# Attention recommender: streamed first-iteration start-up, padding-only zero fills, and final-weight reduction spread over two slots per stream

A Trainium2 kernel in raw Bass, reviewed for correctness before it was run.

## The reference

~~~python
import numpy as np
import jax
import jax.numpy as jnp
def _softmax(x, axis=-1):
    return jax.nn.softmax(x, axis=axis)
def _gelu(x):
    return jax.nn.gelu(x, approximate=True)
def _silu(x):
    return jax.nn.silu(x)
def _sigmoid(x):
    return jax.nn.sigmoid(x)
def _layernorm(x, axis=-1, eps=1e-05):
    m = jnp.mean(x, axis=axis, keepdims=True)
    v = jnp.var(x, axis=axis, keepdims=True)
    return (x - m) / jnp.sqrt(v + eps)
def _scatter_add(tgt, idx, src, axis=0):
    return tgt.at[idx].add(src)
def _segment_sum(src, seg, n):
    return jax.ops.segment_sum(src, seg, n)
kernel_name = 'mk_rec_standalone_d1_rec_r8_655b7a'
def setup_inputs(seed: int=0):
    np.random.seed(seed)
    _w = jnp.asarray
    def _rec_inputs():
        import jax
        import jax.numpy as jnp
        _rk = jax.random.key(seed)
        r_x = jax.random.randint(jax.random.fold_in(_rk, 1), (2048, 24), 0, 1000, jnp.int32)
        return r_x
    r_x = _rec_inputs()
    def _L0_rec_setup():
        import jax, jax.numpy as jnp
        import numpy as np
        FIELD_DIMS = [1000] * 24
        OFFSETS = np.concatenate([[0], np.cumsum(FIELD_DIMS)[:-1]]).astype(np.int64)
        NUM_FIELDS = len(FIELD_DIMS)
        EMBED_DIM = 128
        N_ATT_LAYERS = 3
        N_HEADS = 2
        key = jax.random.key(seed)
        ks = jax.random.split(key, 10)
        B = 2048
        F, E = (NUM_FIELDS, EMBED_DIM)
        D = F * E
        x = jax.random.randint(ks[0], (B, F), 0, 1000, dtype=jnp.int64)
        emb_table = jax.random.normal(ks[1], (sum(FIELD_DIMS), E), jnp.float32) * 0.05
        Wq = jax.random.normal(ks[2], (N_ATT_LAYERS, E, E), jnp.float32) * (1.0 / np.sqrt(E))
        Wk = jax.random.normal(ks[3], (N_ATT_LAYERS, E, E), jnp.float32) * (1.0 / np.sqrt(E))
        Wv = jax.random.normal(ks[4], (N_ATT_LAYERS, E, E), jnp.float32) * (1.0 / np.sqrt(E))
        final_w = jax.random.normal(ks[5], (D, 1), jnp.float32) * 0.0001
        W1 = jax.random.normal(ks[6], (D, 32), jnp.float32) * (1.0 / np.sqrt(D))
        b1 = jnp.zeros((32,), jnp.float32)
        W2 = jax.random.normal(ks[7], (32, 32), jnp.float32) * (1.0 / np.sqrt(32))
        b2 = jnp.zeros((32,), jnp.float32)
        W3 = jax.random.normal(ks[8], (32, 1), jnp.float32) * (1.0 / np.sqrt(32))
        b3 = jnp.zeros((1,), jnp.float32)
        return dict(x=x, emb_table=emb_table, Wq=Wq, Wk=Wk, Wv=Wv, final_w=final_w, W1=W1, b1=b1, W2=W2, b2=b2, W3=W3, b3=b3)
    _L0_rec_all = _L0_rec_setup()
    _L0_rec_in = {k: v for k, v in _L0_rec_all.items() if k in ('emb_table', 'Wq', 'Wk', 'Wv', 'final_w', 'W1', 'b1', 'W2', 'b2', 'W3', 'b3')}
    del _L0_rec_all
    return {'r_x': r_x, 'L0_rec_emb_table': _L0_rec_in['emb_table'], 'L0_rec_Wq': _L0_rec_in['Wq'], 'L0_rec_Wk': _L0_rec_in['Wk'], 'L0_rec_Wv': _L0_rec_in['Wv'], 'L0_rec_final_w': _L0_rec_in['final_w'], 'L0_rec_W1': _L0_rec_in['W1'], 'L0_rec_b1': _L0_rec_in['b1'], 'L0_rec_W2': _L0_rec_in['W2'], 'L0_rec_b2': _L0_rec_in['b2'], 'L0_rec_W3': _L0_rec_in['W3'], 'L0_rec_b3': _L0_rec_in['b3']}
def reference(r_x, L0_rec_emb_table, L0_rec_Wq, L0_rec_Wk, L0_rec_Wv, L0_rec_final_w, L0_rec_W1, L0_rec_b1, L0_rec_W2, L0_rec_b2, L0_rec_W3, L0_rec_b3):
    import jax
    import jax.numpy as jnp
    def _L0_rec_ref(x, emb_table, Wq, Wk, Wv, final_w, W1, b1, W2, b2, W3, b3):
        import jax, jax.numpy as jnp
        import numpy as np
        FIELD_DIMS = [1000] * 24
        OFFSETS = np.concatenate([[0], np.cumsum(FIELD_DIMS)[:-1]]).astype(np.int64)
        NUM_FIELDS = len(FIELD_DIMS)
        EMBED_DIM = 128
        N_ATT_LAYERS = 3
        N_HEADS = 2
        B, F = x.shape
        E, H = (EMBED_DIM, N_HEADS)
        dh = E // H
        ids = x + jnp.asarray(OFFSETS)
        e = emb_table[ids]
        att = e
        for l in range(N_ATT_LAYERS):
            Q = (att @ Wq[l]).reshape(B, F, H, dh)
            K = (att @ Wk[l]).reshape(B, F, H, dh)
            V = (att @ Wv[l]).reshape(B, F, H, dh)
            scores = jnp.einsum('bfhd,bghd->bhfg', Q, K)
            probs = jax.nn.softmax(scores, axis=-1)
            out = jnp.einsum('bhfg,bghd->bfhd', probs, V).reshape(B, F, E)
            att = out + att
        att_out = att.reshape(B, F * E) @ final_w
        d = e.reshape(B, F * E)
        h = jax.nn.relu(d @ W1 + b1)
        h = jax.nn.relu(h @ W2 + b2)
        dnn_out = jax.nn.sigmoid(h @ W3 + b3)
        return jax.nn.sigmoid(att_out + dnn_out)
    y = _L0_rec_ref(r_x, L0_rec_emb_table, L0_rec_Wq, L0_rec_Wk, L0_rec_Wv, L0_rec_final_w, L0_rec_W1, L0_rec_b1, L0_rec_W2, L0_rec_b2, L0_rec_W3, L0_rec_b3)
    return y
_drawn_inputs = setup_inputs
def setup_inputs(seed=0):
    import zlib
    import numpy as np
    out = dict(_drawn_inputs(seed))
    spreads = {'L0_rec_b1': (0.0, 0.8), 'L0_rec_b2': (0.0, 0.8)}
    factors = {'L0_rec_emb_table': 8.0,
     'L0_rec_Wq': 8.0,
     'L0_rec_Wk': 8.0,
     'L0_rec_Wv': 8.0,
     'L0_rec_final_w': 8.0,
     'L0_rec_W1': 8.0,
     'L0_rec_W2': 8.0,
     'L0_rec_W3': 8.0}
    for name, (base, spread) in spreads.items():
        noise = np.random.default_rng([zlib.crc32(name.encode()), seed]).standard_normal(out[name].shape)
        drawn = base * np.exp(spread * noise) if base else spread * noise
        out[name] = jnp.asarray(drawn.astype(out[name].dtype))
    for name, factor in factors.items():
        out[name] = (out[name] * factor).astype(out[name].dtype)
    return out
~~~

## The kernel before

This version passed the check below.

~~~python
import concourse.bass as bass
from concourse import mybir
from contextlib import ExitStack
def attention_recommender_kernel(
    nc: bass.Bass,
    x: bass.AP,
    emb_table: bass.AP,
    Wq: bass.AP,
    Wk: bass.AP,
    Wv: bass.AP,
    final_w: bass.AP,
    W1: bass.AP,
    b1: bass.AP,
    W2: bass.AP,
    b2: bass.AP,
    W3: bass.AP,
    b3: bass.AP,
    consts: bass.AP,
    out: bass.AP,
):
    fp32 = mybir.dt.float32
    i32 = mybir.dt.int32
    f32r = mybir.dt.float32r
    ALU = mybir.AluOpType
    ACT = mybir.ActivationFunctionType
    AX = mybir.AxisListType
    B, F = x.shape
    E = emb_table.shape[1]
    L = Wq.shape[0]
    HID = W1.shape[1]
    H = 2
    DH = E // H
    P = 128
    Q = 32
    QB = P // Q
    SB = 16
    T = SB // QB
    NS = 4
    ITB = NS * SB
    NI = B // ITB
    JOBS = L * NS
    LAST = NI - 1
    ROWS = SB * F
    GPS = ROWS // P
    NG = B * F // P
    PREP = JOBS - NS
    DNN0 = 4
    DNN_SLOTS = 3
    FM = F // QB
    CH = 512
    x_rows = x.rearrange("b f -> (b f)").rearrange("(c n p) -> n c p", c=NG // P, p=P)
    w1_v = W1.rearrange("(f e) h -> e f h", f=F)
    fw_v = final_w.rearrange("(f e) o -> f (e o)", f=F)
    ctx = ExitStack()
    with ctx:
        def sb(name, shape, dt=fp32):
            return ctx.enter_context(nc.sbuf_tensor(name, shape, dt))
        def pb(name, shape):
            return ctx.enter_context(nc.psum_tensor(name, shape, fp32))
        def sem(name):
            return ctx.enter_context(nc.semaphore(name))
        cst = sb("cst", [P, P + HID + 3])
        ident = cst[:, 0:P]
        fold = cst[:, P:P + HID]
        field_base = cst[:, P + HID:P + HID + 3]
        wq_sb = sb("wq_sb", [P, L, E])
        wk_sb = sb("wk_sb", [P, L, E])
        wv_sb = sb("wv_sb", [P, L, E])
        wqT = sb("wqT", [P, L, E])
        wkT = sb("wkT", [P, L, E])
        mT_high = sb("mT_high", [P, L, H, E], f32r)
        mT_low = sb("mT_low", [P, L, H, E], f32r)
        w1_sb = sb("w1_sb", [P, F, HID])
        fw_rows = sb("fw_rows", [F, E])
        fwT = sb("fwT", [P, F])
        b1_sb = sb("b1_sb", [P, 1])
        b2_sb = sb("b2_sb", [P, 1])
        b3_sb = sb("b3_sb", [P, 1])
        w2_blocks = sb("w2_blocks", [P, P])
        w3_col = sb("w3_col", [P, 1])
        w3_blocks = sb("w3_blocks", [P, P])
        ones = sb("ones", [P, Q])
        x_int = sb("x_int", [P, NG // P, P], i32)
        x_f = sb("x_f", [P, NG // P, P])
        ids = sb("ids", [P, NG], i32)
        ids_now = sb("ids_now", [P, NS * GPS], i32)
        rows = sb("rows", [P, NS * GPS, E])
        eT = sb("eT", [P, NS, SB, Q])
        attT = sb("attT", [P, NS, SB, Q])
        high = sb("high", [P, 2, ROWS], f32r)
        low = sb("low", [P, 2, ROWS], f32r)
        keys = sb("keys", [P, H, SB, F])
        values = sb("values", [P, 3, T, E])
        centred = sb("centred", [P, 2, T * H, F])
        probs = sb("probs", [P, 2, T * H, Q])
        probsT = sb("probsT", [P, 2, T * H, Q])
        blocks = sb("blocks", [P, 3, T * H, QB, F])
        row_max = sb("row_max", [P, T * H])
        row_sum = sb("row_sum", [P, T * H])
        row_inv = sb("row_inv", [P, T * H])
        weighted = sb("weighted", [P, SB, F])
        att_part = sb("att_part", [P, B])
        h1_part = sb("h1_part", [P, B])
        h1 = sb("h1", [P, CH])
        h2 = sb("h2", [P, CH])
        dnn = sb("dnn", [P, CH])
        logit = sb("logit", [P, CH])
        y = sb("y", [P, CH])
        keys_ps = pb("keys_ps", [P, H, 512])
        values_ps = pb("values_ps", [P, T, E])
        scores_ps = pb("scores_ps", [P, 2, 512])
        out_ps = pb("out_ps", [P, 512])
        turn_ps = pb("turn_ps", [P, 512])
        dnn_ps = pb("dnn_ps", [P, 512])
        loaded = sem("loaded")
        tail_loaded = sem("tail_loaded")
        x_loaded = sem("x_loaded")
        cst_loaded = sem("cst_loaded")
        zeroed = sem("zeroed")
        x_float = sem("x_float")
        x_turned = sem("x_turned")
        ids_ready = sem("ids_ready")
        w_turned = sem("w_turned")
        w_copied = sem("w_copied")
        m_done = sem("m_done")
        m_high = sem("m_high")
        m_copied = sem("m_copied")
        ids_copied = sem("ids_copied")
        high_done = sem("high_done")
        low_done = sem("low_done")
        w3_done = sem("w3_done")
        gathered = [sem(f"gathered{s}") for s in range(NS)]
        rows_turned = sem("rows_turned")
        rows_free = sem("rows_free")
        e_copied = sem("e_copied")
        keys_done = sem("keys_done")
        keys_copied = sem("keys_copied")
        values_done = sem("values_done")
        values_copied = sem("values_copied")
        scores_done = sem("scores_done")
        maxed = sem("maxed")
        centred_done = sem("centred_done")
        exp_done = sem("exp_done")
        summed = sem("summed")
        inverted = sem("inverted")
        normed = sem("normed")
        probs_turned = sem("probs_turned")
        blocks_done = sem("blocks_done")
        out_done = sem("out_done")
        att_done = sem("att_done")
        weighted_done = sem("weighted_done")
        part_done = sem("part_done")
        dnn_done = sem("dnn_done")
        dnn_copied = sem("dnn_copied")
        tail_pe = sem("tail_pe")
        h1_done = sem("h1_done")
        h2_done = sem("h2_done")
        sig_done = sem("sig_done")
        logit_done = sem("logit_done")
        y_done = sem("y_done")
        stored = sem("stored")
        N_ZEROED = 8
        block = ctx.enter_context(nc.Block())
        @block.sync
        def _(sp):
            sp.dma_start(x_int[:], x_rows).then_inc(x_loaded, 16)
            sp.dma_start(cst[:], consts).then_inc(cst_loaded, 16)
            sp.dma_start(wq_sb[:], Wq.rearrange("l e n -> e l n")).then_inc(loaded, 16)
            sp.dma_start(wk_sb[:], Wk.rearrange("l e n -> e l n")).then_inc(loaded, 16)
            sp.dma_start(fw_rows[:], fw_v).then_inc(loaded, 16)
            sp.dma_start(wv_sb[:], Wv.rearrange("l e n -> e l n")).then_inc(loaded, 16)
            sp.dma_start(w1_sb[:], w1_v).then_inc(loaded, 16)
            sp.dma_start(b3_sb[:], b3[None, :].to_broadcast([P, 1])).then_inc(loaded, 16)
            sp.wait_ge(zeroed, N_ZEROED)
            for c in range(P // HID):
                p = slice(c * HID, (c + 1) * HID)
                sp.dma_start(w2_blocks[p, p], W2).then_inc(tail_loaded, 16)
                sp.dma_start(w3_col[p, :], W3).then_inc(tail_loaded, 16)
                sp.dma_start(b1_sb[p, :], b1[:, None]).then_inc(tail_loaded, 16)
                sp.dma_start(b2_sb[p, :], b2[:, None]).then_inc(tail_loaded, 16)
            sp.wait_ge(y_done, 1)
            sp.dma_start(out.rearrange("(c n) o -> c (n o)", n=CH), y[0:P:Q, :]).then_inc(stored, 16)
            sp.wait_ge(stored, 16)
        N_LOADED = 16 * 6
        N_TAIL_LOADED = 16 * 4 * (P // HID)
        @block.gpsimd
        def _(pool):
            def gather_iteration(i, first):
                if not first:
                    pool.wait_ge(gathered[NS - 1], 16 * GPS * i)
                nc.gpsimd.tensor_copy(ids_now[:], ids[:, bass.ds(i * (NS * GPS), NS * GPS)]).then_inc(ids_copied, 1)
                pool.wait_ge(ids_copied, i + 1)
                for s in range(NS):
                    if not first:
                        pool.wait_ge(rows_turned, (i - 1) * NS + s + 1)
                        pool.sem_inc(rows_free, 1)
                    for k in range(GPS):
                        nc.gpsimd.indirect_dma_start(
                            out=rows[:, s * GPS + k, :], out_offset=None, in_=emb_table,
                            in_offset=bass.IndirectOffsetOnAxis(ap=ids_now[:, s * GPS + k:s * GPS + k + 1], axis=0),
                        ).then_inc(gathered[s], 16)
            nc.gpsimd.memset(blocks[:], 0.0).then_inc(zeroed, 1)
            nc.gpsimd.memset(ones[:], 1.0).then_inc(zeroed, 1)
            nc.gpsimd.memset(w2_blocks[:], 0.0).then_inc(zeroed, 1)
            nc.gpsimd.memset(w3_blocks[:], 0.0).then_inc(zeroed, 1)
            pool.wait_ge(ids_ready, 1)
            gather_iteration(0, True)
            pool.wait_ge(ids_ready, NG // P)
            with pool.Fori(1, NI) as i:
                gather_iteration(i, False)
        @block.tensor
        def _(pe):
            def turn_rows(i, s):
                n = i * NS + s
                pe.wait_ge(gathered[s], (i + 1) * (16 * GPS))
                pe.wait_ge(e_copied, n + 1)
                for k in range(GPS):
                    last = nc.tensor.transpose(turn_ps[:, k * P:(k + 1) * P], rows[:, s * GPS + k, :], ident)
                last.then_inc(rows_turned, 1)
            def slot(i, c, first=False, drain=False):
                k = i * JOBS + c
                if not (first and c < 1) and c - 1 < JOBS:
                    b = (c - 1) % JOBS
                    src = eT if b < NS else attT
                    st = b % NS
                    pe.wait_ge(keys_copied, k)
                    if not (first and c < 3):
                        pe.wait_ge(centred_done, k - 2)
                    for m in range(SB):
                        q, t = m % QB, m // QB
                        last = nc.tensor.matmul(
                            scores_ps[q * Q:(q + 1) * Q, b % 2, t * H * F:(t + 1) * H * F].rearrange(
                                "p (h g) -> p h g", h=H),
                            src[:, st, m, :], keys[:, :, m, :], start=True, stop=True)
                    last.then_inc(scores_done, 1)
                if not (first and c < 3):
                    b = (c - 3) % JOBS
                    pe.wait_ge(blocks_done, k - 2)
                    pe.wait_ge(values_copied, k - 2)
                    if not (first and c < 4):
                        pe.wait_ge(att_done, k - 3)
                    for t in range(T):
                        for h in range(H):
                            last = nc.tensor.matmul(
                                out_ps[h * DH:(h + 1) * DH, t * QB * F:(t + 1) * QB * F],
                                values[:, b % 3, t, h * DH:(h + 1) * DH],
                                blocks[:, b % 3, t * H + h, :, :], start=True, stop=True)
                    last.then_inc(out_done, 1)
                if not drain:
                    lay, st = c // NS, c % NS
                    src = eT if lay == 0 else attT
                    pe.wait_ge(low_done, k + 1)
                    for h in range(H):
                        passes = ((mT_high, high), (mT_high, low), (mT_low, high))
                        for n, (m_part, in_part) in enumerate(passes):
                            last = nc.tensor.matmul(keys_ps[:, h, 0:ROWS], m_part[:, lay, h, :], in_part[:, c % 2, :],
                                                    start=(n == 0), stop=(n == len(passes) - 1))
                    last.then_inc(keys_done, 1)
                if not drain:
                    if not (first and c < 1):
                        pe.wait_ge(values_copied, k)
                    if lay == 0:
                        pe.wait_ge(e_copied, i * NS + st + 2)
                    else:
                        pe.wait_ge(att_done, k - NS + 1)
                    for t in range(T):
                        last = nc.tensor.matmul(
                            values_ps[:, t, :], src[:, st, t * QB:(t + 1) * QB, :].rearrange("p b f -> p (b f)"),
                            wv_sb[:, lay, :], start=True, stop=True)
                    last.then_inc(values_done, 1)
                if not drain and DNN0 <= c < DNN0 + DNN_SLOTS:
                    if c == DNN0 and not first:
                        pe.wait_ge(dnn_copied, i)
                    step = FM // DNN_SLOTS
                    for m in range((c - DNN0) * step, (c - DNN0 + 1) * step):
                        for q in range(QB):
                            f = m * QB + q
                            last = nc.tensor.matmul(
                                dnn_ps[q * Q:(q + 1) * Q, 0:ITB], w1_sb[:, f, :],
                                eT[:, :, :, f], start=(m == 0), stop=(m == FM - 1))
                    if c == DNN0 + DNN_SLOTS - 1:
                        last.then_inc(dnn_done, 1)
            pe.wait_ge(cst_loaded, 16)
            for c in range(NG // P):
                pe.wait_ge(x_float, c + 1)
                if c:
                    pe.wait_ge(ids_ready, c)
                nc.tensor.transpose(turn_ps[:, 0:P], x_f[:, c, :], ident).then_inc(x_turned, 1)
            pe.wait_ge(loaded, N_LOADED)
            for lay in range(L):
                if lay:
                    pe.wait_ge(w_copied, lay)
                nc.tensor.transpose(out_ps[:, 0:P], wq_sb[:, lay, :], ident)
                nc.tensor.transpose(out_ps[:, P:2 * P], wk_sb[:, lay, :], ident).then_inc(w_turned, 1)
                pe.wait_ge(w_copied, lay + 1)
                if lay:
                    pe.wait_ge(m_copied, lay)
                for h in range(H):
                    last = nc.tensor.matmul(keys_ps[:, h, 0:E], wkT[h * DH:(h + 1) * DH, lay, :],
                                            wqT[h * DH:(h + 1) * DH, lay, :], start=True, stop=True)
                last.then_inc(m_done, 1)
            pe.wait_ge(ids_ready, NG // P)
            nc.tensor.transpose(turn_ps[:, 0:F], fw_rows[:, :], ident[0:F, 0:F]).then_inc(m_done, 1)
            pe.wait_ge(m_copied, L)
            pe.wait_ge(zeroed, N_ZEROED)
            for s in range(NS):
                turn_rows(0, s)
            for c in range(JOBS):
                slot(0, c, first=True)
                if c >= PREP:
                    turn_rows(1, c - PREP)
            with pe.Fori(1, LAST) as i:
                for c in range(JOBS):
                    slot(i, c)
                    if c >= PREP:
                        turn_rows(i + 1, c - PREP)
            for c in range(JOBS):
                slot(LAST, c)
            for c in range(JOBS, JOBS + 3):
                slot(LAST, c, drain=True)
            pe.wait_ge(dnn_copied, NI)
            pe.wait_ge(part_done, NI * NS)
            pe.wait_ge(tail_loaded, N_TAIL_LOADED)
            pe.wait_ge(w3_done, 1)
            for c in range(B // CH):
                nc.tensor.matmul(keys_ps[c * Q:(c + 1) * Q, 0, :], fold, h1_part[:, c * CH:(c + 1) * CH],
                                 start=True, stop=True).then_inc(tail_pe, 1)
            for c in range(B // CH):
                last = nc.tensor.matmul(out_ps[c * Q:(c + 1) * Q, :], ones[:], att_part[:, c * CH:(c + 1) * CH],
                                        start=True, stop=True)
            pe.wait_ge(h1_done, 1)
            nc.tensor.matmul(keys_ps[:, 1, :], w2_blocks[:], h1[:], start=True, stop=True).then_inc(tail_pe, 1)
            pe.wait_ge(h2_done, 1)
            nc.tensor.matmul(turn_ps[:, :], w3_blocks[:], h2[:], start=True, stop=True).then_inc(tail_pe, 1)
        @block.scalar
        def _(act):
            def copy_rows(i, s, first):
                act.wait_ge(rows_turned, i * NS + s + 1)
                if not first:
                    act.wait_ge(dnn_done, i)
                    act.wait_ge(att_done, (i - 1) * JOBS + s + 1)
                nc.scalar.copy(eT[:, s, :, 0:F],
                               turn_ps[:, 0:ROWS].rearrange("p (b f) -> p b f", b=SB)).then_inc(e_copied, 1)
            def high_part(j, i, c, first=False):
                st = c % NS
                if c % JOBS < NS:
                    src = eT
                    act.wait_ge(e_copied, (i + c // JOBS) * NS + st + 2)
                else:
                    src = attT
                    act.wait_ge(att_done, j - NS + 1)
                if not (first and c < 2):
                    act.wait_ge(keys_done, j - 1)
                nc.scalar.copy(high[:, c % 2, :].rearrange("p (b f) -> p b f", b=SB),
                               src[:, st, :, 0:F]).then_inc(high_done, 1)
            def slot(i, c, first=False, drain=False, last_it=False):
                k = i * JOBS + c
                if not (first and c < 1) and c - 1 < JOBS:
                    b = (c - 1) % JOBS
                    act.wait_ge(values_done, k)
                    if not (first and c < 4):
                        act.wait_ge(out_done, k - 3)
                    nc.scalar.copy(values[:, b % 3, :, :], values_ps[:, :, :]).then_inc(values_copied, 1)
                if not (first and c < 2) and c - 2 < JOBS:
                    b = (c - 2) % JOBS
                    act.wait_ge(probs_turned, k - 1)
                    if not (first and c < 5):
                        act.wait_ge(out_done, k - 4)
                    for q in range(QB):
                        p = slice(q * Q, (q + 1) * Q)
                        last = nc.scalar.copy(blocks[p, b % 3, :, q, :], probsT[p, b % 2, :, 0:F])
                    last.then_inc(blocks_done, 1)
                if not (first and c < 1) and c - 1 < JOBS:
                    b = (c - 1) % JOBS
                    act.wait_ge(centred_done, k)
                    if not (first and c < 3):
                        act.wait_ge(probs_turned, k - 2)
                    nc.scalar.activation(probs[:, b % 2, :, 0:F], centred[:, b % 2, :, :],
                                         ACT.Exp).then_inc(exp_done, 1)
                if not drain and not (c == JOBS - 1 and last_it):
                    high_part(k + 1, i, c + 1, first)
                if not drain:
                    act.wait_ge(keys_done, k + 1)
                    if not (first and c < 1):
                        act.wait_ge(scores_done, k)
                    nc.scalar.copy(keys[:].rearrange("p h b f -> p h (b f)"), keys_ps[:, :, 0:ROWS]).then_inc(keys_copied, 1)
                if not drain and c == DNN0 + DNN_SLOTS:
                    act.wait_ge(dnn_done, i + 1)
                    nc.scalar.copy(h1_part[:, bass.ds(i * ITB, ITB)], dnn_ps[:, 0:ITB]).then_inc(dnn_copied, 1)
            for lay in range(L):
                act.wait_ge(w_turned, lay + 1)
                nc.scalar.copy(wqT[:, lay, :], out_ps[:, 0:P])
                nc.scalar.copy(wkT[:, lay, :], out_ps[:, P:2 * P]).then_inc(w_copied, 1)
                act.wait_ge(m_done, lay + 1)
                nc.scalar.copy(mT_high[:, lay, :, :], keys_ps[:, :, 0:E]).then_inc(m_high, 1)
            act.wait_ge(m_done, L + 1)
            nc.scalar.copy(fwT[:], turn_ps[:, 0:F]).then_inc(e_copied, 1)
            act.wait_ge(zeroed, N_ZEROED)
            for s in range(NS):
                copy_rows(0, s, True)
                if s == 0:
                    high_part(0, 0, 0, first=True)
            for c in range(JOBS):
                slot(0, c, first=True)
                if c >= PREP:
                    copy_rows(1, c - PREP, False)
            with act.Fori(1, LAST) as i:
                for c in range(JOBS):
                    slot(i, c)
                    if c >= PREP:
                        copy_rows(i + 1, c - PREP, False)
            for c in range(JOBS):
                slot(LAST, c, last_it=True)
            for c in range(JOBS, JOBS + 3):
                slot(LAST, c, drain=True)
            act.wait_ge(tail_pe, 4)
            nc.scalar.activation(h1[:], keys_ps[:, 0, :], ACT.Relu, bias=b1_sb[:]).then_inc(h1_done, 1)
            act.wait_ge(tail_pe, 5)
            nc.scalar.activation(h2[:], keys_ps[:, 1, :], ACT.Relu, bias=b2_sb[:]).then_inc(h2_done, 1)
            act.wait_ge(tail_pe, 6)
            nc.scalar.activation(dnn[:], turn_ps[:, :], ACT.Sigmoid, bias=b3_sb[:]).then_inc(sig_done, 1)
            act.wait_ge(logit_done, 1)
            nc.scalar.activation(y[:], logit[:], ACT.Sigmoid).then_inc(y_done, 1)
        @block.vector
        def _(dve):
            def slot(i, c, first=False, drain=False):
                k = i * JOBS + c
                if not (first and c < 2) and c - 2 < JOBS:
                    b = (c - 2) % JOBS
                    dve.wait_ge(normed, k - 1)
                    if not (first and c < 4):
                        dve.wait_ge(blocks_done, k - 3)
                    nc.vector.transpose(probsT[:, b % 2, :, :].rearrange("p a g -> p (a g)"),
                                        probs[:, b % 2, :, :].rearrange("p a g -> p (a g)")).then_inc(probs_turned, 1)
                if not drain:
                    src = eT if c < NS else attT
                    dve.wait_ge(high_done, k + 1)
                    nc.vector.tensor_tensor(low[:, c % 2, :].rearrange("p (b f) -> p b f", b=SB), src[:, c % NS, :, 0:F],
                                            high[:, c % 2, :].rearrange("p (b f) -> p b f", b=SB),
                                            ALU.subtract).then_inc(low_done, 1)
                softmax = not (first and c < 1) and c - 1 < JOBS
                b1_ = (c - 1) % 2
                if softmax:
                    sc = scores_ps[:, b1_, 0:T * H * F].rearrange("p (a g) -> p a g", g=F)
                    dve.wait_ge(scores_done, k)
                    nc.vector.reduce_max(row_max[:], sc, axis=AX.X).then_inc(maxed, 1)
                    dve.wait_ge(maxed, k)
                    if not (first and c < 3):
                        dve.wait_ge(exp_done, k - 2)
                    nc.vector.tensor_tensor(centred[:, b1_, :, :], sc,
                                            row_max[:].unsqueeze(2).to_broadcast([P, T * H, F]),
                                            ALU.subtract).then_inc(centred_done, 1)
                residual = not (first and c < 3)
                lay, st = (c - 3) % JOBS // NS, (c - 3) % NS
                weigh = residual and lay == L - 1
                n = (i if c >= 3 else i - 1) * NS + st
                if residual:
                    dve.wait_ge(out_done, k - 2)
                    nc.vector.tensor_tensor(attT[:, st, :, 0:F],
                                            out_ps[:, 0:ROWS].rearrange("p (b f) -> p b f", b=SB),
                                            (eT if lay == 0 else attT)[:, st, :, 0:F], ALU.add).then_inc(att_done, 1)
                if softmax:
                    dve.wait_ge(exp_done, k)
                    nc.vector.reduce_sum(row_sum[:], probs[:, b1_, :, 0:F], axis=AX.X).then_inc(summed, 1)
                if weigh:
                    dve.wait_ge(att_done, k - 2)
                    nc.vector.tensor_tensor(weighted[:], attT[:, st, :, 0:F],
                                            fwT[:].unsqueeze(1).to_broadcast([P, SB, F]),
                                            ALU.mult).then_inc(weighted_done, 1)
                if softmax:
                    dve.wait_ge(summed, k)
                    nc.vector.reciprocal(row_inv[:], row_sum[:]).then_inc(inverted, 1)
                if weigh:
                    dve.wait_ge(weighted_done, n + 1)
                    nc.vector.reduce_sum(att_part[:, bass.ds(n * SB, SB)], weighted[:], axis=AX.X).then_inc(part_done, 1)
                if softmax:
                    dve.wait_ge(inverted, k)
                    nc.vector.tensor_tensor(probs[:, b1_, :, 0:F], probs[:, b1_, :, 0:F],
                                            row_inv[:].unsqueeze(2).to_broadcast([P, T * H, F]),
                                            ALU.mult).then_inc(normed, 1)
            nc.vector.memset(eT[:], 0.0).then_inc(zeroed, 1)
            nc.vector.memset(attT[:], 0.0).then_inc(zeroed, 1)
            nc.vector.memset(probs[:], 0.0).then_inc(zeroed, 1)
            nc.vector.memset(probsT[:], 0.0).then_inc(zeroed, 1)
            dve.wait_ge(x_loaded, 16)
            for c in range(NG // P):
                nc.vector.tensor_copy(x_f[:, c, :], x_int[:, c, :]).then_inc(x_float, 1)
            dve.wait_ge(cst_loaded, 16)
            for c in range(NG // P):
                dve.wait_ge(x_turned, c + 1)
                for r in range(3):
                    first_col = (r - c * P) % 3
                    last = nc.vector.tensor_scalar(ids[:, c * P + first_col:(c + 1) * P:3],
                                                   turn_ps[:, first_col:P:3],
                                                   field_base[:, r:r + 1], None, ALU.add)
                last.then_inc(ids_ready, 1)
            dve.wait_ge(zeroed, N_ZEROED)
            for lay in range(L):
                dve.wait_ge(m_high, lay + 1)
                nc.vector.tensor_tensor(mT_low[:, lay, :, :], keys_ps[:, :, 0:E], mT_high[:, lay, :, :],
                                        ALU.subtract).then_inc(m_copied, 1)
            dve.wait_ge(e_copied, 1)
            for c in range(JOBS):
                slot(0, c, first=True)
            with dve.Fori(1, LAST) as i:
                for c in range(JOBS):
                    slot(i, c)
            for c in range(JOBS + 3):
                slot(LAST, c, drain=(c >= JOBS))
            dve.wait_ge(tail_loaded, N_TAIL_LOADED)
            for c in range(P // HID):
                p = slice(c * HID, (c + 1) * HID)
                last = nc.vector.tensor_copy(w3_blocks[p, p], w3_col[p, :].to_broadcast([HID, HID]))
            last.then_inc(w3_done, 1)
            dve.wait_ge(sig_done, 1)
            nc.vector.tensor_tensor(logit[:], out_ps[:, :], dnn[:], ALU.add).then_inc(logit_done, 1)
_INS = ['r_x', 'L0_rec_emb_table', 'L0_rec_Wq', 'L0_rec_Wk', 'L0_rec_Wv', 'L0_rec_final_w', 'L0_rec_W1',
        'L0_rec_b1', 'L0_rec_W2', 'L0_rec_b2', 'L0_rec_W3', 'L0_rec_b3']
def _constants(np):
    P, HID, F, DIM = 128, 32, 24, 1000
    ident = np.eye(P, dtype=np.float32)
    fold = np.tile(np.eye(HID, dtype=np.float32), (P // HID, 1))
    p = np.arange(P)
    base = np.stack([((P * n + p) % F) * DIM for n in range(3)], axis=1).astype(np.float32)
    return np.ascontiguousarray(np.concatenate([ident, fold, base], axis=1))
def kernel(**inputs):
    import numpy as _np
    import concourse.bacc as _bacc
    from concourse import mybir as _mybir
    from concourse.bass_utils import run_bass_kernel_spmd as _run
    nc = _bacc.Bacc("TRN2", target_bir_lowering=False, num_devices=1)
    arrays, args = {}, []
    for name in _INS:
        a = _np.ascontiguousarray(inputs[name])
        arrays[f"in_{name}_dram"] = a
        args.append(nc.dram_tensor(f"in_{name}_dram", a.shape, _mybir.dt.from_np(a.dtype), kind="ExternalInput").ap())
    consts = _constants(_np)
    arrays["consts_dram"] = consts
    args.append(nc.dram_tensor("consts_dram", consts.shape, _mybir.dt.float32, kind="ExternalInput").ap())
    args.append(nc.dram_tensor("out_0_dram", (2048, 1), _mybir.dt.float32, kind="ExternalOutput").ap())
    attention_recommender_kernel(nc, *args)
    r = _run(nc, [arrays], core_ids=[0])
    return r.results[0]["out_0_dram"]
~~~

## The change

The change shortens the start-up by letting the first job begin as soon as stream 0's rows are turned and copied; streams 1 to 3 follow one slot later each. The Vector engine's zero fills shrink to the padding columns `F:Q`, run after the ids are computed, and drop `probsT`, which the transpose writes in full. The product with `fwT` and its reduction, formerly both in one slot for four consecutive slots, are spread over eight slots, one operation per slot. The last two streams are finished in a short loop after the drain.

~~~diff
--- before.py
+++ after.py
@@ -158,9 +158,9 @@
         sig_done = sem("sig_done")
         logit_done = sem("logit_done")
         y_done = sem("y_done")
         stored = sem("stored")
-        N_ZEROED = 8
+        N_ZEROED = 7
         block = ctx.enter_context(nc.Block())
         @block.sync
         def _(sp):
             sp.dma_start(x_int[:], x_rows).then_inc(x_loaded, 16)
@@ -302,12 +302,13 @@
             pe.wait_ge(ids_ready, NG // P)
             nc.tensor.transpose(turn_ps[:, 0:F], fw_rows[:, :], ident[0:F, 0:F]).then_inc(m_done, 1)
             pe.wait_ge(m_copied, L)
             pe.wait_ge(zeroed, N_ZEROED)
-            for s in range(NS):
-                turn_rows(0, s)
+            turn_rows(0, 0)
             for c in range(JOBS):
                 slot(0, c, first=True)
+                if c < NS - 1:
+                    turn_rows(0, c + 1)
                 if c >= PREP:
                     turn_rows(1, c - PREP)
             with pe.Fori(1, LAST) as i:
                 for c in range(JOBS):
@@ -376,9 +377,10 @@
                     if not (first and c < 3):
                         act.wait_ge(probs_turned, k - 2)
                     nc.scalar.activation(probs[:, b % 2, :, 0:F], centred[:, b % 2, :, :],
                                          ACT.Exp).then_inc(exp_done, 1)
-                if not drain and not (c == JOBS - 1 and last_it):
+                late = first and c < NS - 1
+                if not drain and not (c == JOBS - 1 and last_it) and not late:
                     high_part(k + 1, i, c + 1, first)
                 if not drain:
                     act.wait_ge(keys_done, k + 1)
                     if not (first and c < 1):
@@ -395,14 +397,15 @@
                 nc.scalar.copy(mT_high[:, lay, :, :], keys_ps[:, :, 0:E]).then_inc(m_high, 1)
             act.wait_ge(m_done, L + 1)
             nc.scalar.copy(fwT[:], turn_ps[:, 0:F]).then_inc(e_copied, 1)
             act.wait_ge(zeroed, N_ZEROED)
-            for s in range(NS):
-                copy_rows(0, s, True)
-                if s == 0:
-                    high_part(0, 0, 0, first=True)
+            copy_rows(0, 0, True)
+            high_part(0, 0, 0, first=True)
             for c in range(JOBS):
                 slot(0, c, first=True)
+                if c < NS - 1:
+                    copy_rows(0, c + 1, True)
+                    high_part(c + 1, 0, c + 1, first=True)
                 if c >= PREP:
                     copy_rows(1, c - PREP, False)
             with act.Fori(1, LAST) as i:
                 for c in range(JOBS):
@@ -451,38 +454,36 @@
                                             row_max[:].unsqueeze(2).to_broadcast([P, T * H, F]),
                                             ALU.subtract).then_inc(centred_done, 1)
                 residual = not (first and c < 3)
                 lay, st = (c - 3) % JOBS // NS, (c - 3) % NS
-                weigh = residual and lay == L - 1
-                n = (i if c >= 3 else i - 1) * NS + st
+                w = (c + 1) % JOBS
+                weigh = w < 2 * NS and not (first and c < JOBS - 1)
+                ws = w // 2
+                n = (i if c >= JOBS - 1 else i - 1) * NS + ws
                 if residual:
                     dve.wait_ge(out_done, k - 2)
                     nc.vector.tensor_tensor(attT[:, st, :, 0:F],
                                             out_ps[:, 0:ROWS].rearrange("p (b f) -> p b f", b=SB),
                                             (eT if lay == 0 else attT)[:, st, :, 0:F], ALU.add).then_inc(att_done, 1)
                 if softmax:
                     dve.wait_ge(exp_done, k)
                     nc.vector.reduce_sum(row_sum[:], probs[:, b1_, :, 0:F], axis=AX.X).then_inc(summed, 1)
-                if weigh:
-                    dve.wait_ge(att_done, k - 2)
-                    nc.vector.tensor_tensor(weighted[:], attT[:, st, :, 0:F],
+                if weigh and w % 2 == 0:
+                    dve.wait_ge(att_done, (i if c >= JOBS - 1 else i - 1) * JOBS + (L - 1) * NS + ws + 1)
+                    nc.vector.tensor_tensor(weighted[:], attT[:, ws, :, 0:F],
                                             fwT[:].unsqueeze(1).to_broadcast([P, SB, F]),
                                             ALU.mult).then_inc(weighted_done, 1)
                 if softmax:
                     dve.wait_ge(summed, k)
                     nc.vector.reciprocal(row_inv[:], row_sum[:]).then_inc(inverted, 1)
-                if weigh:
+                if weigh and w % 2 == 1:
                     dve.wait_ge(weighted_done, n + 1)
                     nc.vector.reduce_sum(att_part[:, bass.ds(n * SB, SB)], weighted[:], axis=AX.X).then_inc(part_done, 1)
                 if softmax:
                     dve.wait_ge(inverted, k)
                     nc.vector.tensor_tensor(probs[:, b1_, :, 0:F], probs[:, b1_, :, 0:F],
                                             row_inv[:].unsqueeze(2).to_broadcast([P, T * H, F]),
                                             ALU.mult).then_inc(normed, 1)
-            nc.vector.memset(eT[:], 0.0).then_inc(zeroed, 1)
-            nc.vector.memset(attT[:], 0.0).then_inc(zeroed, 1)
-            nc.vector.memset(probs[:], 0.0).then_inc(zeroed, 1)
-            nc.vector.memset(probsT[:], 0.0).then_inc(zeroed, 1)
             dve.wait_ge(x_loaded, 16)
             for c in range(NG // P):
                 nc.vector.tensor_copy(x_f[:, c, :], x_int[:, c, :]).then_inc(x_float, 1)
             dve.wait_ge(cst_loaded, 16)
@@ -493,8 +494,11 @@
                     last = nc.vector.tensor_scalar(ids[:, c * P + first_col:(c + 1) * P:3],
                                                    turn_ps[:, first_col:P:3],
                                                    field_base[:, r:r + 1], None, ALU.add)
                 last.then_inc(ids_ready, 1)
+            nc.vector.memset(eT[:, :, :, F:Q], 0.0).then_inc(zeroed, 1)
+            nc.vector.memset(attT[:, :, :, F:Q], 0.0).then_inc(zeroed, 1)
+            nc.vector.memset(probs[:, :, :, F:Q], 0.0).then_inc(zeroed, 1)
             dve.wait_ge(zeroed, N_ZEROED)
             for lay in range(L):
                 dve.wait_ge(m_high, lay + 1)
                 nc.vector.tensor_tensor(mT_low[:, lay, :, :], keys_ps[:, :, 0:E], mT_high[:, lay, :, :],
@@ -506,8 +510,19 @@
                 for c in range(JOBS):
                     slot(i, c)
             for c in range(JOBS + 3):
                 slot(LAST, c, drain=(c >= JOBS))
+            for w in range(JOBS + 3 - (JOBS - 1), 2 * NS):
+                n = LAST * NS + w // 2
+                if w % 2 == 0:
+                    dve.wait_ge(att_done, LAST * JOBS + (L - 1) * NS + w // 2 + 1)
+                    dve.wait_ge(part_done, n)
+                    nc.vector.tensor_tensor(weighted[:], attT[:, w // 2, :, 0:F],
+                                            fwT[:].unsqueeze(1).to_broadcast([P, SB, F]),
+                                            ALU.mult).then_inc(weighted_done, 1)
+                else:
+                    dve.wait_ge(weighted_done, n + 1)
+                    nc.vector.reduce_sum(att_part[:, n * SB:(n + 1) * SB], weighted[:], axis=AX.X).then_inc(part_done, 1)
             dve.wait_ge(tail_loaded, N_TAIL_LOADED)
             for c in range(P // HID):
                 p = slice(c * HID, (c + 1) * HID)
                 last = nc.vector.tensor_copy(w3_blocks[p, p], w3_col[p, :].to_broadcast([HID, HID]))
~~~

## The check

The check is the build for the chip, then a run in the instruction-level simulator with its race detector on. The run must end, and the outputs must be finite and agree with the reference within bounds. The ways it can end:

A. it passes
B. a data race: two accesses to the same memory (SBUF, PSUM or DRAM) that nothing orders, a PSUM bank conflict among them
C. a semaphore race: a wait that different increments can meet, or an increment or clear that is not ordered with a wait and can change what the wait sees
D. deadlock or hang: instructions wait on each other for ever, whether the build finds the cycle, the simulator stops, or the run times out
E. NaN or inf turns up in an output or on the way
F. wrong values: finite, but they differ from the reference by more than the check allows
G. a read of memory that was never written or still holds another tile's data, or an access out of bounds
H. the build refuses the kernel: no space, an operand or instruction that the hardware rules do not allow, or a check of the builder such as low-precision accumulation
I. the chip stops the program with an error

## The review, before the run

Constants: NS=4, JOBS=12, NI=32, LAST=31, F=24, Q=32.

**Zero fills.** GpSimd gives four increments of `zeroed` and Vector three, so `N_ZEROED = 7` is the exact total and a wait for 7 covers every fill. Scores and values read `eT` and `attT` over all 32 columns. Columns 24:32 come from the fills, and 0:24 come from `copy_rows` or the residual. `probs` columns 24:32 are zeroed in both buffers, and Exp writes the rest. The 32×32 transpose writes all 256 columns of a `probsT` buffer, and `probs_turned` precedes its reader. The fills now follow the ids loop; GpSimd's four do not wait for Vector, so no cycle arises.

**Start-up.** `turn_rows(0, c + 1)` waits for `e_copied` ≥ c+2, which is `copy_rows(0, c)`, so `turn_ps` is free.
- On Scalar, slot c<3 skips its inner `high_part`. After the slot it runs `copy_rows(0, c + 1, True)` and `high_part(c + 1, ...)`.
- PE slot 1 needs `low_done` ≥ 2. That needs `high_done` ≥ 2, then `rows_turned` ≥ 2, which PE issued before slot 1.
- Scalar slot 1's Exp needs `centred_done` ≥ 1. Vector produces it after low 2 and PE's scores for job 0, and neither depends on later Scalar work.
- Slots 2 and 3 follow the same pattern. Slot 3 is not `late`, so job 4's high part comes from the slot as before. Each job gets exactly one high part.
- `high[0]` is reused at job 2 behind `keys_done` ≥ 1.
- The DNN matmul reads all of `eT` from slot 4. PE waited for `e_copied` ≥ 5 in slot 3.
- GpSimd's second gather waits for `rows_turned` 1 to 4, still in order.

**Spread weighting.** With w=(c+1)%12, stream 0 is multiplied at c=11 and reduced at c=0. Streams 1, 2 and 3 are multiplied at c=1, 3, 5 and reduced at c=2, 4, 6 of the next iteration.
- The layer-2 residuals of streams 0 to 3 land at c=11, 0, 1, 2. The waits `(i-1)*12+10..12`, or `i*12+9` at c=11, name exactly those increments.
- `attT` streams 0 to 3 are overwritten at c=3, 4, 5, 6, each after its multiply. The tightest case is stream 3, multiplied at c=5 and overwritten at c=6. Slot 5 waits on `inverted` after the multiply and slot 6 begins with a wait on `normed`, so the multiply is finished.
- `weighted` is rewritten one slot after its reduction. The wait on `normed` at k-1 lies between them, the same ordering the earlier version used.
- In the first iteration only c=11 qualifies, so no unwritten `attT` is read.

**Drain.** At LAST, c=11 to 14 give w=0 to 3: n=124 multiply and reduce, then n=125 multiply and reduce. `range(JOBS + 3 - (JOBS - 1), 2 * NS)` is 4..7.
- w=4 needs `att_done` ≥ 383 (residual at c=13) and `part_done` ≥ 126, both reached.
- w=6 needs 384 and 127.
- `part_done` ends at 128, which equals PE's `NI * NS`. PE's tail reads `att_part` only after that.

**Other checks.** In the loop, `bass.ds(n * SB, SB)` starts at (i-1)*64+ws*16, in range for i=1..30. No PSUM bank gains a reader or writer; `turn_ps` still alternates through `rows_turned` and `e_copied`. The fills have at most three free dimensions. Products and reduction order are unchanged, so numerics are too.

Least trust: the multiply of `attT` stream 3 at c=5 against the residual at c=6. It is ordered only through later same-engine waits, but those waits are present.

A 92%, B 3%, C 1%, D 2%, E 0.5%, F 0.5%, G 0.5%, H 0.4%, I 0.1%.

Forecast: A

## The result

The version passed the check.

## An earlier try

An earlier version of this change deadlocked:

~~~text
DeadlockException: Deadlock detected!
simulate(): machine quiescent with 20 timeline(s) still parked — deadlock:
  core 0 I-177: parked on SemWait { wait: SyncWait { sync_type: semaphore, id: 121, ant_name: Some("rows_turned"), wait_mode: sem_ge_reg, wait_value: None, wait_reg: Some("Pool_tmp_174") }, receive_overhead_ns: 8 }
  core 0 I-1991: parked on SemWait { wait: SyncWait { sync_type: semaphore, id: 121, ant_name: Some("rows_turned"), wait_mode: sem_ge_imm, wait_value: Some(3), wait_reg: None }, receive_overhead_ns: 8 }
  core 0 I-1993: parked on DeviceAcquire { device: Engine { engine: Activation, component: WAIT_STAGE }, role: OTHER, parts: DeviceParts { mask: 65535, mode: 0 } }
  core 0 I-1995: parked on DeviceAcquire { device: Engine { engine: Activation, component: WAIT_STAGE }, role: OTHER, parts: DeviceParts { mask: 65535, mode: 0 } }
  core 0 I-1997: parked on DeviceAcquire { device: Engine { engine: Activation, component: WAIT_STAGE }, role: OTHER, parts: DeviceParts { mask: 65535, mode: 0 } }
[cut]
~~~

From that version to this one:

~~~diff
--- before.py
+++ after.py
@@ -378,7 +378,8 @@
                         act.wait_ge(probs_turned, k - 2)
                     nc.scalar.activation(probs[:, b % 2, :, 0:F], centred[:, b % 2, :, :],
                                          ACT.Exp).then_inc(exp_done, 1)
-                if not drain and not (c == JOBS - 1 and last_it):
+                late = first and c < NS - 1
+                if not drain and not (c == JOBS - 1 and last_it) and not late:
                     high_part(k + 1, i, c + 1, first)
                 if not drain:
                     act.wait_ge(keys_done, k + 1)
@@ -400,9 +401,10 @@
             copy_rows(0, 0, True)
             high_part(0, 0, 0, first=True)
             for c in range(JOBS):
+                slot(0, c, first=True)
                 if c < NS - 1:
                     copy_rows(0, c + 1, True)
-                slot(0, c, first=True)
+                    high_part(c + 1, 0, c + 1, first=True)
                 if c >= PREP:
                     copy_rows(1, c - PREP, False)
             with act.Fori(1, LAST) as i:
@@ -513,6 +515,7 @@
                 n = LAST * NS + w // 2
                 if w % 2 == 0:
                     dve.wait_ge(att_done, LAST * JOBS + (L - 1) * NS + w // 2 + 1)
+                    dve.wait_ge(part_done, n)
                     nc.vector.tensor_tensor(weighted[:], attT[:, w // 2, :, 0:F],
                                             fwT[:].unsqueeze(1).to_broadcast([P, SB, F]),
                                             ALU.mult).then_inc(weighted_done, 1)
~~~

## Which parts matter

Each of these was run through the same check:

- the change without its part at lines 306 to 380 (from `for s in range(NS):`) of the kernel before: deadlocked ("DeadlockException: Deadlock detected! / simulate(): machine quiescent with 29 timeline(s) still parked — deadlock: /   core 0 I-177: parked on SemWait { wait: SyncWait { sync_type: semaphore, id: 121, ant_name: Some("rows_turned"), wait_mode: sem_ge_reg, wait_value: None, wait_reg: Some("Pool_tmp_174") }, receive_overhead_ns: 8 }")
- the change without its part at lines 473 to 484 (from `if weigh:`) of the kernel before: failed with a semaphore race ("SemaphoreRace: SP (I-61) waits for semaphore $104 zeroed >= 7, which can be met by Pool (I-82) (incremented it to 1), Pool (I-83) (incremented it to 2), DVE (I-2740) (incremented it to 3), Pool (I-84) (incremented it to 4), DVE (I-2741) (incremented it to 5), Pool (I-85) (incremented it to 6), DVE (I-2742) (incremented it to 7) and also by Pool (I-82) (incremented it to 1), Pool (I-83) (incremented it to 2), DVE (I-2740) (incremented it to 3), Pool (I-84) (incremented it to 4), DVE (I-2741) (incremented it to 5), DVE (I-2742) (incremented it to 7), DVE (")
- the change without its part at lines 497 to 510 (from `dve.wait_ge(zeroed, N_ZEROED)`) of the kernel before: deadlocked ("DeadlockException: Deadlock detected! / simulate(): machine quiescent with 22 timeline(s) still parked — deadlock: /   core 0 I-151: parked on SemWait { wait: SyncWait { sync_type: semaphore, id: 121, ant_name: Some("rows_turned"), wait_mode: sem_ge_reg, wait_value: None, wait_reg: Some("Pool_tmp_148") }, receive_overhead_ns: 8 }")

## Why

**Start-up order.** Within the start-up loop, Scalar now runs `slot(0, c, first=True)`, then `copy_rows(0, c + 1, True)`, then `high_part(c + 1, 0, c + 1, first=True)`. PE runs slot c, then `turn_rows(0, c + 1)`.

The earlier try had Scalar's copy in front of the slot, and it deadlocked. In code order:
- Scalar ran `copy_rows(0, 1)`, slot 0, then `copy_rows(0, 2)`, then slot 1.
- PE ran slot 0, `turn_rows(0, 1)`, slot 1, then `turn_rows(0, 2)`.

`copy_rows(0, 2)` waits for `rows_turned` ≥ 3. That is the only fixed wait for 3 on this semaphore, and it matches the parked I-1991. The third increment comes from PE's `turn_rows(0, 2)`, which follows PE's slot 1. PE's slot 1 stops earlier, at `pe.wait_ge(values_copied, k)` with k = 1. Scalar gives that first increment at the top of its slot 1, behind the copy it is stuck on.

With the copy after the slot, Scalar's slot 1 needs only `rows_turned` ≥ 2 in front of it, and PE supplies that before its own slot 1. Slots 2 and 3 resolve the same way:
- Values are copied at the top of Scalar's slot.
- PE's slot then finishes.
- After slot 2 the last stream's rows are turned; no start-up rows follow slot 3.

**The `late` guard.** Moving the copy would have created a second block without it. In slot 0 the inner `high_part` for job 1 waits for `e_copied` ≥ 3. Only `fwT` and `copy_rows(0, 0)` have counted by then, and the third increment comes later on the same engine. The first left-out run restores PE's four turns at the front and drops `late` together, and it deadlocked. By reading, either reversal closes a cycle. The printed line names only the Pool's `rows_turned` wait, so the run does not separate the two.

**Fill count.** GpSimd gives four increments of `zeroed` and Vector three, which is exactly `N_ZEROED = 7`.
- With the old four Vector fills kept beside the new three, 11 increments faced waits for 7. The tool reported a semaphore race on `zeroed >= 7`.
- Without the new fills only four increments exist, so Vector's own `dve.wait_ge(zeroed, N_ZEROED)` cannot pass. That run deadlocked.

Both runs also reverted other edits: the parity test on the reduction in the first, the closing loop in the second. They say nothing certain about those. By reading, dropping the closing loop leaves `part_done` at 126 against PE's 128; not run alone.

The fills could move behind the ids loop because PE's `x_f` transposes come before its wait on `zeroed`. Dropping the `probsT` fill is sound because the transpose writes all 256 columns of the buffer. Zeros reach it through the padding columns of `probs`.

**Spread weighting.** Layer-2 residuals land at c = 11, 0, 1, 2 and the multiplies run at c = 11, 1, 3, 5. The layer-0 residuals overwrite `attT` at c = 3, 4, 5, 6. The tightest pair is stream 3: multiply in slot 5, overwrite in slot 6. Slot 6 opens with `dve.wait_ge(normed, k - 1)`, satisfied by an instruction issued after that multiply. The same wait separates a reduction from the next write of `weighted`.

**Closing loop.** Slots 13 and 14 have no softmax, so no later `normed` separates the w = 3 reduction in slot 14 from the w = 4 multiply. `dve.wait_ge(part_done, n)` with n = 126 does. The earlier try lacked it but had already stopped at the start-up cycle, so whether its absence would be reported was not run.

## On a chip

No chip run is shown, and nothing shown measures the gain from the earlier start or the spread reduction. The tight reuse of `attT` and `weighted` relies on a later Vector instruction's completion standing for earlier ones. The Trainium skill's page "PSUM — Partial Sum Buffer" says the Vector queue is strict FIFO, but nothing shown tests this reuse on silicon.

## The review in hindsight

The forecast was right. The deciding steps were the start-up trace ("PE slot 1 needs `low_done` ≥ 2 … which PE issued before slot 1"), the exact count of seven `zeroed` increments, and the drain arithmetic ending at `part_done` 128.

There is one real gap. The start-up trace followed `low_done`, `high_done` and Exp, but never PE's `pe.wait_ge(values_copied, k)` in slot 1. That is the edge which, read against the earlier try's order, closes its cycle. "Slots 2 and 3 follow the same pattern" was also asserted without walking most of their waits. Both hold here: in slots 1 and 2 Scalar copies values at the top of its slot, before the next `copy_rows`, and no start-up copy follows slot 3, whose inner `high_part` waits for the first `att_done`, which Vector gives from PE's slot-3 output without later Scalar work. The remark that `late` gives each job exactly one high part was correct, but it did not say that an inner `high_part` left in place would wait on a copy later on its own engine.

## What to carry to other kernels

When start-up work is interleaved with pipeline slots, write both engines' order side by side and check every wait in each slot, including those on buffers the change does not touch. A copy placed before or after a slot can decide between progress and a cycle. When fills are added, dropped or moved, recount the increments against the waited total: too many gave a semaphore race here, and the run left with too few deadlocked. Where drain code drops the steps that carried an ordering wait, look for the wait that replaces it.
